# A change to a kernel

A Trainium2 kernel in raw Bass. Each change is traced through the code before it is run; then its result is given, and at the end why.

## The inputs

From the reference program:

~~~python
kernel_name = 'mk_flamingo_gated_d1_seqx_r4_53f67a'
~~~

The reference program's inputs, by name, type and shape:

~~~text
x: float32 [4, 512, 512]
itok_BxS_13_99985: int32 [4, 512]
ctx_2048: float32 [4, 512, 512]
g_xattn: float32 [1]
g_ffn: float32 [1]
L0_ffn_Wr: float32 [512, 8]
L0_ffn_br: float32 [8]
L0_ffn_Wd: float32 [8, 512, 16]
L0_ffn_bd: float32 [8, 16]
L0_ffn_Wu: float32 [8, 16, 512]
L0_ffn_bu: float32 [8, 512]
~~~

## The kernel

This version passes the check below. Parts that the changes do not touch are left out, as marked.

~~~python
import numpy as np
import concourse.bass as bass
from concourse import mybir
from contextlib import ExitStack
def kernel_body(
    nc: bass.Bass,
    x: bass.AP,
    tok: bass.AP,
    ctx_w: bass.AP,
    g_xattn: bass.AP,
    g_ffn: bass.AP,
    Wr: bass.AP,
    br: bass.AP,
    Wd: bass.AP,
    bd: bass.AP,
    Wu: bass.AP,
    bu: bass.AP,
    out: bass.AP,
):
    fp32, fp16 = mybir.dt.float32, mybir.dt.float16
    i32, u32 = mybir.dt.int32, mybir.dt.uint32
    ALU = mybir.AluOpType
    ACT = mybir.ActivationFunctionType
    AX = mybir.AxisListType
    P = 128
    B, S, D = x.shape
    N = B * S
    E = ctx_w.shape[0]
    KC = D // P
    C = N // P
    T = N // P
    NP = T + E - 1
    LATE = E - 1
    VOCAB = 25000
    PER_EXPERT = VOCAB // E
    EF, _, R = Wd.shape
    ER = EF * R
    HC = ER + EF
    BONUS = 3.0 * (1.0 - min(1 / 1250, 1.0))
    EPS = 1e-5
    WK = 10
    PK = 15
    SB = 127 + 63 + WK
    ONE_EXP = float(1 << 23)
# ... lines 45 to 47 left out
    with ctx:
        def sb(name, shape, dt=fp32):
            return ctx.enter_context(nc.sbuf_tensor(name, shape, dt))
        def pb(name, shape, dt=fp32):
            return ctx.enter_context(nc.psum_tensor(name, shape, dt))
        def sem(name):
            return ctx.enter_context(nc.semaphore(name))
        ident = sb("ident", [P, P])
        before = sb("before", [P, P])
        ones = sb("ones", [P, P])
        slot_no = sb("slot_no", [P, P])
# ... lines 59 to 130 left out
        Q = 32
# ... lines 132 to 144 left out
        out_coef = sb("out_coef", [P, 1])
        xs = sb("xs", [P, 2 * T, D])
        x1 = xs[:, T:2 * T, :]
        st1 = sb("st1", [P, 6])
        mv1 = sb("mv1", [P, 2])
        st2 = sb("st2", [P, 6])
        mv2 = sb("mv2", [P, 2])
        ve = sb("ve", [P, 2, T])
        rs = sb("rs", [P, 2, T])
# ... lines 154 to 164 left out
        h2T_lo = sb("h2T_lo", [P, KC, P], fp16)
        hid = sb("hid", [P, HC])
        top8 = sb("top8", [P, 8])
        arg8 = sb("arg8", [P, 8], u32)
        arg8f = sb("arg8f", [P, 8])
        gate_cell = sb("gate_cell", [P, 5])
        gap = sb("gap", [P, 1])
        half_tanh = sb("half_tanh", [P, 1])
        half_first = sb("half_first", [P, EF])
        half_second = sb("half_second", [P, EF])
        half_sum = sb("half_sum", [P, EF])
        half_dif = sb("half_dif", [P, EF])
        w8 = sb("w8", [P, EF])
        weighted = sb("weighted", [P, ER])
        w_rep = sb("w_rep", [P, 3, Q])
        wtT_hi = sb("wtT_hi", [P, P], fp16)
# ... lines 181 to 188 left out
        ps_wT = pb("ps_wT", [P, KC, P])
        ps_o = pb("ps_o", [P, D])
        s_tok = sem("s_tok")
        s_wload = [sem(f"s_wload{e}") for e in range(E)]
# ... lines 193 to 238 left out
        stats2 = sem("stats2")
        aggr2 = sem("aggr2")
        rstd2 = sem("rstd2")
        rs_step = sem("rs_step")
        normed2 = sem("normed2")
# ... lines 244 to 246 left out
        hid_mm = sem("hid_mm")
        hid_done = sem("hid_done")
        top_done = sem("top_done")
        arg_done = sem("arg_done")
        argf_done = sem("argf_done")
        gap_done = sem("gap_done")
        tanh_done = sem("tanh_done")
        halves_done = sem("halves_done")
        mix_done = sem("mix_done")
        w8_done = sem("w8_done")
        weighted_done = sem("weighted_done")
        wtT_done = sem("wtT_done")
        wtT_hi_done = sem("wtT_hi_done")
        wtT_lo_done = sem("wtT_lo_done")
        o_mm = sem("o_mm")
        out_done = sem("out_done")
        block = ctx.enter_context(nc.Block())
        def some(n, off, i):
            return 0 <= i + off < n
        def pipeline(eng, step, first, pairs, tiles):
            def work(i):
                return ([(some(NP, off, i), i + off == 0) for off in pairs]
                        + [(some(T, off, i), i + off == 0) for off in tiles])
            end = max(NP - min(pairs), T - min(tiles))
            while first < end:
                last = first + 1
                while last < end and work(last) == work(first):
                    last += 1
                if last == first + 1:
                    step(first, first)
                else:
                    odd = (last - first) % 2
                    if odd:
                        step(first, first)
                    with eng.Fori(0, (last - first) // 2) as n:
                        step(n * 2 + (first + odd), first)
                        step(n * 2 + (first + odd + 1), first)
                first = last
        def col(k):
            return bass.ds(k, 1)
        def flat(row):
            return row.rearrange("p o d -> p (o d)")
        def wait_last(eng, done, k):
            if not (isinstance(k, int) and k == 0):
                eng.wait_ge(done, k)
        AHEAD = 4
        w_banks = [[ps_pT, ps_y, ps_wT, ps_o], [ps_h2T, ps_pT, ps_y, ps_wT],
                   [ps_y, ps_h2T, ps_wT, ps_o], [ps_h2T, ps_wT, ps_o, ps_hid]]
        def w_bank(e, kc):
            bank = w_banks[e][kc]
            return bank[:, :, :].rearrange("p c q -> p (c q)") if len(bank.shape) == 3 else bank[:, :]
        def last_in_bank(e, kc):
            before_it = [n + 1 for n in range(e * KC + kc)
                         if w_banks[n // KC][n % KC] is w_banks[e][kc]]
            return before_it[-1] if before_it else 0
        @block.sync
        def _(sp):
            sp.dma_start(tok_i[:, :], tok.rearrange("b (q c) -> (b q) c", c=C)).then_inc(s_tok, 16)
            def load_weights(e):
                sp.dma_start(w_nat[:, e, :, :], ctx_w[e, :, :].rearrange("(c p) k -> p c k", p=P))\
                  .then_inc(s_wload[e], 16)
            load_weights(0)
            load_weights(1)
            load_weights(2)
            for t in range(T):
                sp.wait_ge(s_gather[t], 16)
                sp.sem_inc(x_in, 1)
                if t == 0:
                    sp.dma_start(gates_in[:, 0:1], g_xattn.rearrange("(a n) -> a n", a=1).to_broadcast([P, 1])).then_inc(s_gates_in, 16)
                    sp.dma_start(gates_in[:, 1:2], g_ffn.rearrange("(a n) -> a n", a=1).to_broadcast([P, 1])).then_inc(s_gates_in, 16)
                    load_weights(3)
                    sp.dma_start(b_in[:, 0:ER], bd.rearrange("(a e) r -> a (e r)", a=1).to_broadcast([P, ER])).then_inc(s_small, 16)
                    sp.dma_start(b_in[:, ER:HC], br.rearrange("(a e) -> a e", a=1).to_broadcast([P, EF])).then_inc(s_small, 16)
                    sp.dma_start(wr_nat[:, :, :], Wr.rearrange("(p c) e -> p c e", c=KC)).then_inc(s_small, 16)
                    sp.dma_start(wd_nat[:, :, :, :], Wd.rearrange("e (p c) r -> p e (c r)", c=KC)).then_inc(s_small, 16)
                    sp.dma_start(wu_nat[:, :], Wu.rearrange("e r d -> (e r) d")).then_inc(s_small, 16)
                    sp.wait_ge(s_const, 2)
                    for n in range(3):
                        sp.dma_start(bu_nat[n * Q:n * Q + EF, :], bu[:, :]).then_inc(s_small, 16)
            sp.wait_ge(s_scatter, 16 * T)
        @block.gpsimd
        def _(pool):
            g = nc.gpsimd
            g.memset(neg_half[:, :], -0.5).then_inc(s_pool, 1)
            g.memset(before[:, :], 1.0).then_inc(s_pool, 1)
            g.memset(ident[:, :], 0.0).then_inc(s_pool, 1)
            g.memset(ones[:, :], 1.0)
            pool.wait_ge(s_pool, 3)
            g.affine_select(out=ident[:, :], in_=ident[:, :], compare_op=ALU.not_equal, fill=1.0,
                            base=0, pattern=[[-1, P]], channel_multiplier=1)
            g.affine_select(out=before[:, :], in_=before[:, :], compare_op=ALU.is_gt, fill=0.0,
                            base=0, pattern=[[1, P]], channel_multiplier=-1)
            g.iota(row_id1[:, :], pattern=[[1, C]], base=1, channel_multiplier=C,
                   allow_small_or_imprecise_dtypes=True)
            g.iota(pair_no[:, :], pattern=[[1, NP]], base=0, channel_multiplier=0,
                   allow_small_or_imprecise_dtypes=True)
            g.iota(slot_no[:, :], pattern=[[1, P]], base=0, channel_multiplier=0,
                   allow_small_or_imprecise_dtypes=True).then_inc(s_const, 1)
            g.memset(bu_nat[:, :], 0.0)
            g.memset(w_rep[:, :, :], 0.0)
            g.memset(sq_parts[:, :], 0.0).then_inc(s_const, 1)
            pool.wait_ge(s_gather_rows, 1)
            def gather(t):
                if t < T:
                    g.indirect_dma_start(
                        out=xs[:, t, :], out_offset=None, in_=x_rows[:, :],
                        in_offset=bass.IndirectOffsetOnAxis(ap=rows_of[:, t:t + 1], axis=0),
                    ).then_inc(s_gather[t], 16)
            for t in range(AHEAD):
                gather(t)
            steps = [0]
            def then(ins):
                steps[0] += 1
                ins.then_inc(rs_step, 1)
                pool.wait_ge(rs_step, steps[0])
            def rstd(n, mv, k, done):
                then(g.tensor_scalar(ve[:, n, k:k + 1], mv[:, 1:2], EPS, None, ALU.add))
                then(g.tensor_tensor(rs[:, n, k:k + 1], ve[:, n, k:k + 1], neg_half[:, :], ALU.pow))
                g.tensor_scalar(mrs[:, n, k:k + 1], mv[:, 0:1], -1.0, rs[:, n, k:k + 1],
                                ALU.mult, ALU.mult).then_inc(done, 1)
            for i in range(-3, T + LATE + 3):
                if some(T, 3, i):
                    pool.wait_ge(aggr1, i + 4)
                    rstd(0, mv1, i + 3, rstd1)
                gather(i + 3 + AHEAD)
                k = i - 1 - LATE
                if 0 <= k < T:
                    pool.wait_ge(aggr2, k + 1)
                    rstd(1, mv2, k, rstd2)
                k = i - 3 - LATE
                if 0 <= k < T:
                    pool.wait_ge(out_done, k + 1)
                    g.indirect_dma_start(
                        out=out_rows[:, :],
                        out_offset=bass.IndirectOffsetOnAxis(ap=rows_of[:, k:k + 1], axis=0),
                        in_=x1[:, k, :], in_offset=None,
                    ).then_inc(s_scatter, 16)
        @block.tensor
        def _(pe):
            mm, tr = nc.tensor.matmul, nc.tensor.transpose
            def w_blocks(e, blocks=range(KC)):
                pe.wait_ge(s_wload[e], 16)
                for kc in blocks:
                    if last_in_bank(e, kc):
                        pe.wait_ge(s_wlo, last_in_bank(e, kc))
                    for c in range(KC):
                        last = tr(w_bank(e, kc)[:, c * P:(c + 1) * P],
                                  w_nat[:, e, c, kc * P:(kc + 1) * P], ident[:, :])
                    last.then_inc(s_wT, 1)
            def top_norms_T(e):
                pe.wait_ge(s_partsq, e + 1)
                if e:
                    pe.wait_ge(s_scale, e)
                tr(ps_hid[0:1, 0:P], part_sq[:, e:e + 1], ident[:, :]).then_inc(s_sqT, 1)
            def top_norm(e):
                pe.wait_ge(s_topsq, e + 1)
                mm(ps_hid[:, P:P + 1], ones[0:1, :], top_sq[:, e:e + 1],
                   start=True, stop=True).then_inc(s_topall, 1)
            pe.wait_ge(s_const, 1)
            pe.wait_ge(s_counts, 1)
            mm(ps_hid[:, 0:E], before[:, :], per_row[:, :], start=True, stop=True)
            mm(ps_hid[:, E:2 * E], ones[:, :], per_row[:, :], start=True, stop=True).then_inc(s_rows_mm, 1)
            w_blocks(0)
            pe.wait_ge(s_hot, 1)
            for c in range(C):
                last = mm(ps_hT[:, 0, 0:T], hot_slot[:, c, :], hot_tile[:, c, :],
                          start=(c == 0), stop=(c == C - 1))
            last.then_inc(s_rows_mm, 1)
# ... lines 415 to 424 left out
            def split_product(ps, lhs_hi, lhs_lo, e):
                for kc in range(KC):
                    hi = w_hi[:, bass.ds(e, 1), kc, :].rearrange("p e n -> p (e n)")
                    lo = w_lo[:, bass.ds(e, 1), kc, :].rearrange("p e n -> p (e n)")
                    mm(ps[:, :], lhs_hi[:, kc, :], hi, start=(kc == 0), stop=False)
                    mm(ps[:, :], lhs_hi[:, kc, :], lo, start=False, stop=False)
                    last = mm(ps[:, :], lhs_lo[:, kc, :], hi, start=False, stop=(kc == KC - 1))
                return last
            def expert_of(k):
                return pe.value_load(expert_i[0:1, col(k)], min_val=0, max_val=E - 1)
            def step(i, i0):
                e_last = expert_of(i - 1) if some(NP, -1, i0) else None
                e_now = expert_of(i) if some(NP, 0, i0) else None
                if some(T, -3 - LATE, i0):
                    k = i - 3 - LATE
                    pe.wait_ge(h2T_lo_done, k + 1)
                    wait_last(pe, hid_done, k)
                    for c in range(KC):
                        mm(ps_hid[:, 0:HC], h2T_hi[:, c, :], w_in_hi[:, c, :], start=(c == 0), stop=False)
                        mm(ps_hid[:, 0:HC], h2T_hi[:, c, :], w_in_lo[:, c, :], start=False, stop=False)
                        last = mm(ps_hid[:, 0:HC], h2T_lo[:, c, :], w_in_hi[:, c, :],
                                  start=False, stop=(c == KC - 1))
                    last.then_inc(hid_mm, 1)
                if some(T, -4 - LATE, i0):
                    k = i - 4 - LATE
                    pe.wait_ge(wtT_lo_done, k + 1)
                    wait_last(pe, out_done, k)
                    mm(ps_o[:, :], wtT_hi[:, :], wu_hi[:, :], start=True, stop=False)
                    mm(ps_o[:, :], wtT_hi[:, :], wu_lo[:, :], start=False, stop=False)
                    mm(ps_o[:, :], wtT_lo[:, :], wu_hi[:, :], start=False, stop=False)
                    mm(ps_o[:, :], gwT[:, :], bu3[:, :], start=False, stop=True).then_inc(o_mm, 1)
                if some(NP, -1, i0):
                    k = i - 1
                    pe.wait_ge(prod_done, k + 1)
                    for c in range(KC):
                        last = tr(ps_pT[:, c, :], prod[:, c * P:(c + 1) * P], ident[:, :])
                    last.then_inc(pT_done, 1)
                if some(NP, 0, i0):
                    k = i
                    if isinstance(i, int) and i < E:
                        pe.wait_ge(s_wlo, (i + 1) * KC)
                    pe.wait_ge(hT_lo_done, k + 1)
                    split_product(ps_a, hT_hi, hT_lo, e_now).then_inc(a_done, 1)
                if some(NP, 1, i0):
                    k = i + 1
                    pe.wait_ge(normed1, k + 1)
                    for c in range(KC):
                        last = tr(ps_hT[:, c, :], h[:, c * P:(c + 1) * P], ident[:, :])
                    last.then_inc(hT_done, 1)
                if some(T, -2 - LATE, i0):
                    k = i - 2 - LATE
                    pe.wait_ge(normed2, k + 1)
                    for c in range(KC):
                        last = tr(ps_h2T[:, c, :], h2[:, c, :], ident[:, :])
                    last.then_inc(h2T_done, 1)
                if some(T, -3 - LATE, i0):
                    k = i - 3 - LATE
                    pe.wait_ge(weighted_done, k + 1)
                    wait_last(pe, wtT_lo_done, k)
                    tr(ps_wT[:, 0, :], weighted[:, :], ident[:, :])
                    tr(ps_wT[0:Q3, 1, :], w_rep[:, :, :].rearrange("p a q -> p (a q)"),
                       ident[:, :]).then_inc(wtT_done, 1)
                if some(NP, -1, i0):
                    k = i - 1
                    pe.wait_ge(pT_lo_done, k + 1)
                    wait_last(pe, x1_done, k)
                    if isinstance(k, int) and k == 0:
                        pe.wait_ge(s_wlo, 2 * KC + 1)
                    split_product(ps_y, pT_hi, pT_lo, e_last).then_inc(y_done, 1)
            step(-1, -1)
            top_norms_T(2)
            w_blocks(1, range(1, KC))
            top_norm(2)
            pe.wait_ge(s_expert, 1)
            step(0, 0)
            w_blocks(2)
            step(1, 1)
            top_norms_T(3)
            w_blocks(3, range(0, KC - 1))
            top_norm(3)
            pe.wait_ge(s_scale, E)
            w_blocks(3, range(KC - 1, KC))
            step(2, 2)
            step(3, 3)
            pe.wait_ge(s_ffn_part, 1)
            mm(ps_hid[:, 0:2], ones[:, :], ffn_parts[:, :], start=True, stop=True).then_inc(s_ffn_tot, 1)
            step(4, 4)
            step(5, 5)
            pe.wait_ge(s_ffn_w, 1)
            pipeline(pe, step, 6, (-1, 0, 1), (-2 - LATE, -3 - LATE, -4 - LATE))
        @block.scalar
        def _(act):
            a = nc.scalar.activation
            def square_sums(e, blocks=range(KC)):
                act.wait_ge(s_wload[e], 16)
                for c in blocks:
                    act.wait_ge(s_sq, 1 + e * KC + c)
                    a(sq_act[:, :], w_nat[:, e, c, :], ACT.Square,
                      accum_out=row_sq[:, e, c:c + 1]).then_inc(s_sq, 1)
            def high_parts(e):
                act.wait_ge(s_scale, e + 1)
                for kc in range(KC):
                    act.wait_ge(s_wT, e * KC + kc + 1)
                    a(w_hi[:, e, kc, :], w_bank(e, kc), ACT.Copy, scale=s_w[:, e:e + 1]).then_inc(s_whi, 1)
            def ffn_squares():
                act.wait_ge(s_small, 16 * 8)
                act.wait_ge(s_sq, 1 + E * KC)
                parts = [(wd_nat[:, :, :, :], sq_act[:, :].rearrange("p (e c r) -> p e c r", c=KC, r=R), P),
                         (wr_nat[:, :, :], sq_act[:, 0:KC * EF].rearrange("p (c e) -> p c e", e=EF), P),
                         (b_in[0:1, :], sq_act[0:1, 0:HC], 1),
                         (wu_nat[:, :], sq_act[:, :], ER),
                         (bu_nat[0:EF, :], sq_act[0:EF, :], EF)]
                act.wait_ge(s_ffn_scale, 1)
                for n, (src, dst, rows) in enumerate(parts):
# ... lines 539 to 541 left out
            def ffn_high_parts():
                act.wait_ge(s_ffn_scale, 2)
                a(w_in_hi[:, :, 0:ER].rearrange("p c (e r) -> p e c r", r=R), wd_nat[:, :, :, :],
                  ACT.Copy, scale=s_ffn[:, 0:1])
                a(w_in_hi[:, :, ER:HC], wr_nat[:, :, :], ACT.Copy, scale=s_ffn[:, 0:1])
                a(wu_hi[:, :], wu_nat[:, :], ACT.Copy, scale=s_ffn[:, 1:2])
                a(bu3[:, :], bu_nat[:, :], ACT.Copy, scale=s_ffn[0:Q3, 1:2]).then_inc(s_ffn_hi, 1)
            def step(i, i0):
                if some(NP, -1, i0):
                    k = i - 1
                    act.wait_ge(pT_done, k + 1)
                    wait_last(act, y_done, k)
                    a(pT_hi[:, :, :], ps_pT[:, :, :], ACT.Copy).then_inc(pT_hi_done, 1)
                if some(T, -3 - LATE, i0):
                    k = i - 3 - LATE
                    act.wait_ge(gap_done, k + 1)
                    a(half_tanh[:, :], gap[:, :], ACT.Tanh, scale=half_inv[:, :]).then_inc(tanh_done, 1)
                if some(T, -2 - LATE, i0):
                    k = i - 2 - LATE
                    act.wait_ge(rstd2, k + 1)
                    wait_last(act, h2T_done, k)
                    a(h2[:, :, :], x1[:, col(k), :].rearrange("p o (q c) -> p c (o q)", c=KC),
                      ACT.Identity, bias=mrs[:, 1, col(k)], scale=rs[:, 1, col(k)]).then_inc(normed2, 1)
                if some(NP, 0, i0):
                    k = i
                    act.wait_ge(a_done, k + 1)
                    a(silu[:, :], ps_a[:, :], ACT.Silu, scale=inv_t[:, col(k)]).then_inc(silu_done, 1)
                if some(NP, 1, i0):
                    k = i + 1
                    act.wait_ge(hT_done, k + 1)
                    wait_last(act, a_done, k)
                    a(hT_hi[:, :, :], ps_hT[:, :, :], ACT.Copy).then_inc(hT_hi_done, 1)
                if some(T, -2 - LATE, i0):
                    k = i - 2 - LATE
                    act.wait_ge(h2T_done, k + 1)
                    wait_last(act, hid_mm, k)
                    a(h2T_hi[:, :, :], ps_h2T[:, :, :], ACT.Copy).then_inc(h2T_hi_done, 1)
                if some(T, -3 - LATE, i0):
                    k = i - 3 - LATE
                    act.wait_ge(wtT_done, k + 1)
                    wait_last(act, o_mm, k)
                    a(wtT_hi[:, :], ps_wT[:, 0, :], ACT.Copy)
                    a(gwT[:, :], ps_wT[0:Q3, 1, :], ACT.Copy).then_inc(wtT_hi_done, 1)
                if some(NP, 2, i0):
                    k = i + 2
                    tile = (0 if isinstance(k, int) and k == 0 else
                            act.value_load(pair_tile_i[0:1, col(k)], min_val=0, max_val=T - 1))
                    act.wait_ge(rstd1, k + 1 if some(T, 2, i0) else T)
                    wait_last(act, hT_done, k)
                    a(h[:, :], flat(xs[:, col(tile), :]), ACT.Identity,
                      bias=mrs[:, 0, col(tile)], scale=rs[:, 0, col(tile)]).then_inc(normed1, 1)
            act.wait_ge(s_pool, 1)
            a(sq_act[0:1, 0:1], neg_half[0:1, :], ACT.Silu).then_inc(s_sq, 1)
# ... lines 595 to 620 left out
        def _(dve):
            v = nc.vector
            steps = [0]
            def then(ins):
                steps[0] += 1
                ins.then_inc(s_route, 1)
                dve.wait_ge(s_route, steps[0])
# ... lines 628 to 634 left out
            then(last)
            then(v.tensor_tensor(member[:, :, :], ge[:, 0:E, :], ge[:, 1:E + 1, :], ALU.subtract))
            v.reduce_sum(per_row[:, :], member[:, :, :], axis=AX.X).then_inc(s_counts, 1)
            then(v.tensor_tensor_scan(run[:, :], member[:, :, :].rearrange("p e c -> p (e c)"),
                                      zeros[:, :], 0.0, ALU.add, ALU.add))
            then(v.tensor_copy(prev_end[:, 1:E],
                               run[:, :].rearrange("p (e c) -> p e c", c=C)[:, 0:E - 1, C - 1]))
            then(v.reduce_sum(token_e[:, :], ge[:, 1:E, :].rearrange("p e c -> p c e"), axis=AX.X))
            dve.wait_ge(s_const, 1)
            v.tensor_copy(slot_no16[:, :], slot_no[:, :])
            dve.wait_ge(s_rows_mm, 1)
            totals = ps_hid[:, E:2 * E]
            then(v.scalar_tensor_tensor(shift[:, :], ps_hid[:, 0:E], -1.0, prev_end[:, :],
                                        ALU.add, ALU.subtract))
            then(v.tensor_tensor(shift[:, :], shift[:, :], totals, ALU.subtract))
            then(v.tensor_tensor_scan(end_slot[:, :], totals, zeros[:, 0:E], 0.0, ALU.add, ALU.add))
            v.tensor_copy(start_i[:, :], end_slot[:, 0:E - 1])
            then(v.tensor_tensor(shift[:, :], shift[:, :], end_slot[:, :], ALU.add))
            v.tensor_scalar(start_i[:, :], start_i[:, :], 7, None, ALU.logical_shift_right)
            then(v.tensor_tensor(cand[:, :, :], run[:, :].rearrange("p (e c) -> p e c", c=C),
                                 shift[:, :].unsqueeze(2).to_broadcast([P, E, C]), ALU.add))
            v.tensor_copy(start_f[:, :], start_i[:, :])
            then(v.tensor_tensor(cand[:, :, :], cand[:, :, :], member[:, :, :], ALU.mult))
            v.tensor_tensor(first_pair[:, :], start_f[:, :], pair_no[:, 1:E], ALU.add)
            then(v.reduce_sum(slot1[:, :], cand[:, :, :].rearrange("p e c -> p c e"), axis=AX.X))
            then(v.tensor_copy(slot_i[:, :], slot1[:, :]))
# ... lines 661 to 664 left out
            v.tensor_tensor(hot_slot[:, :, :], in_tile_f[:, :].unsqueeze(2).to_broadcast([P, C, P]),
                            slot_no16[:, :].unsqueeze(1).to_broadcast([P, C, P]), ALU.is_equal)
            then(v.tensor_tensor(is_tile[:, :, :], tile_f[:, :].unsqueeze(2).to_broadcast([P, C, T]),
                                 pair_no[:, 0:T].unsqueeze(1).to_broadcast([P, C, T]), ALU.is_equal))
            v.tensor_tensor(hot_tile[:, :, :], is_tile[:, :, :],
                            row_id1[:, :].unsqueeze(2).to_broadcast([P, C, T]),
                            ALU.mult).then_inc(s_hot, 1)
            then(v.tensor_tensor(pair_f[:, :], tile_f[:, :], token_e[:, :], ALU.add))
            def top_rows(e):
                dve.wait_ge(s_sq, 1 + (e + 1) * KC)
                v.reduce_max(part_sq[:, e:e + 1], row_sq[:, e, :], axis=AX.X).then_inc(s_partsq, 1)
            def top_row(e):
                dve.wait_ge(s_sqT, e + 1)
                v.reduce_max(top_sq[:, e:e + 1], ps_hid[0:1, 0:P], axis=AX.X).then_inc(s_topsq, 1)
            def scale(e):
                dve.wait_ge(s_topall, e + 1)
                then(v.tensor_copy(top_all[:, e:e + 1], ps_hid[:, P:P + 1]))
                then(v.tensor_scalar(half_exp[:, e:e + 1], top_all[:, e:e + 1].bitcast(i32), 24, None,
                                     ALU.logical_shift_right))
                v.tensor_scalar(scale_w[:, e:e + 1], half_exp[:, e:e + 1], -ONE_EXP, SB * ONE_EXP,
                                ALU.mult, ALU.add).then_inc(s_scale, 1)
            def low_parts(e, blocks=range(KC)):
                for kc in blocks:
                    dve.wait_ge(s_whi, e * KC + kc + 1)
                    v.scalar_tensor_tensor(w_lo[:, e, kc, :], w_bank(e, kc), s_w[:, e:e + 1],
                                           w_hi[:, e, kc, :],
                                           ALU.mult, ALU.subtract).then_inc(s_wlo, 1)
            def row_numbers():
                dve.wait_ge(s_rows_mm, 2)
                v.tensor_scalar(rows_of[:, :], ps_hT[:, 0, 0:T], -1.0, None, ALU.add)\
                 .then_inc(s_gather_rows, 1)
            def hot_pairs():
                v.tensor_tensor(hot_pair[:, :, :], pair_f[:, :].unsqueeze(2).to_broadcast([P, C, NP]),
                                pair_no[:, :].unsqueeze(1).to_broadcast([P, C, NP]),
                                ALU.is_equal).then_inc(s_hot_pair, 1)
            def pairs_experts():
                for e in range(E - 1):
                    last = v.tensor_scalar(past[:, e, :], pair_no[:, :], first_pair[:, e:e + 1], None, ALU.is_ge)
                then(last)
                then(v.reduce_sum(expert_f[:, :], past[:, :, :].rearrange("p e t -> p t e"), axis=AX.X))
            def pairs_tiles():
                then(v.tensor_tensor(pair_tile[:, :], pair_no[:, :], expert_f[:, :], ALU.subtract))
                then(v.tensor_scalar(pair_tile[:, :], pair_tile[:, :], float(T - 1), None, ALU.min))
                v.tensor_copy(pair_tile_i[:, :], pair_tile[:, :])
                v.memset(again[:, 0:1], 0.0)
                then(v.tensor_tensor(again[:, 1:NP], pair_tile[:, 1:NP], pair_tile[:, 0:NP - 1], ALU.is_equal))
                then(v.scalar_tensor_tensor(source_f[:, :], again[:, :], float(T), pair_tile[:, :],
                                            ALU.mult, ALU.add))
                v.tensor_copy(source_i[:, :], source_f[:, :])
                dve.wait_ge(s_rows_mm, 3)
# ... lines 715 to 717 left out
            def tables(p0, p1):
                cols, seen = slice(p0, p1), min(p1, E)
                then(v.tensor_copy(half_exp_f[:, 0:seen], half_exp[:, 0:seen]))
                for e in range(seen):
                    last = v.tensor_scalar(exp_of[:, e, cols], expert_f[:, cols], float(e),
                                           half_exp_f[:, e:e + 1], ALU.is_equal, ALU.mult)
                then(last)
                then(v.reduce_sum(exp_t[:, cols], exp_of[:, 0:seen, cols].rearrange("p e t -> p t e"),
                                  axis=AX.X))
                v.tensor_scalar(prod_bits[:, cols], exp_t[:, cols], -ONE_EXP, (SB - PK) * ONE_EXP,
                                ALU.mult, ALU.add)
                then(v.tensor_scalar(inv_bits[:, cols], exp_t[:, cols], ONE_EXP, (254 - SB) * ONE_EXP,
                                     ALU.mult, ALU.add))
                then(v.tensor_tensor(inv2[:, cols], inv_t[:, cols], inv_t[:, cols], ALU.mult))
                then(v.tensor_tensor(inv3[:, cols], inv2[:, cols], inv_t[:, cols], ALU.mult))
# ... lines 733 to 738 left out
            def router_bias():
                dve.wait_ge(s_small, 16 * 8)
                v.tensor_scalar(b_in[:, ER:HC], b_in[:, ER:HC], BONUS, None, ALU.add)\
                 .then_inc(s_ffn_scale, 1)
            def ffn_scales():
                dve.wait_ge(s_ffn_sq, 5)
                then(v.reduce_sum(ffn_parts[:, 0:1], sq_parts[:, 0:3], axis=AX.X))
                then(v.tensor_scalar(ffn_parts[0:1, 0:1], ffn_parts[0:1, 0:1], 1.0, None, ALU.add))
                v.reduce_sum(ffn_parts[:, 1:2], sq_parts[:, 3:5], axis=AX.X).then_inc(s_ffn_part, 1)
                dve.wait_ge(s_ffn_tot, 1)
                then(v.tensor_copy(ffn_tot[:, :], ps_hid[:, 0:2]))
                then(v.tensor_scalar(ffn_half[:, :], ffn_tot[:, :].bitcast(i32), 24, None,
                                     ALU.logical_shift_right))
                then(v.tensor_scalar(ffn_inv_bits[:, :], ffn_half[:, :], ONE_EXP, (254 - SB) * ONE_EXP,
                                     ALU.mult, ALU.add))
                then(v.tensor_scalar(ffn_bits[:, :], ffn_half[:, :], -ONE_EXP, SB * ONE_EXP,
                                     ALU.mult, ALU.add))
                then(v.tensor_tensor(inv_both[:, :], s_ffn_inv[:, 0:1], s_ffn_inv[:, 1:2], ALU.mult))
                then(v.tensor_tensor(out_coef[:, :], inv_both[:, :], gates[:, 1:2], ALU.mult))
                v.tensor_scalar(half_inv[:, :], s_ffn_inv[:, 0:1], 0.5, None, ALU.mult)\
                 .then_inc(s_ffn_scale, 1)
            def ffn_low_parts():
                v.tensor_scalar(b_s[:, :], b_in[:, :], s_ffn[:, 0:1], None, ALU.mult)
                dve.wait_ge(s_ffn_hi, 1)
                for c in range(KC):
                    v.scalar_tensor_tensor(w_in_lo[:, c, 0:ER].rearrange("p (e r) -> p e r", r=R),
                                           wd_nat[:, :, c, :], s_ffn[:, 0:1],
                                           w_in_hi[:, c, 0:ER].rearrange("p (e r) -> p e r", r=R),
                                           ALU.mult, ALU.subtract)
                v.scalar_tensor_tensor(w_in_lo[:, :, ER:HC], wr_nat[:, :, :], s_ffn[:, 0:1],
                                       w_in_hi[:, :, ER:HC], ALU.mult, ALU.subtract)
                v.scalar_tensor_tensor(wu_lo[:, :], wu_nat[:, :], s_ffn[:, 1:2], wu_hi[:, :],
                                       ALU.mult, ALU.subtract)
                low = slice(2 * Q, 2 * Q + EF)
                v.scalar_tensor_tensor(bu3[low, :], bu_nat[low, :], s_ffn[low, 1:2], bu3[low, :],
                                       ALU.mult, ALU.subtract).then_inc(s_ffn_w, 1)
            def gate(n):
                v.memset(gate_cell[:, n:n + 1], 0.0)
            def statistics1(k):
                dve.wait_ge(x_in, k + 1)
                wait_last(dve, aggr1, k)
                gate(0)
                v.bn_stats(st1[:, :], xs[:, col(k), :].rearrange("p o d -> p (o d)")).then_inc(stats1, 1)
                dve.wait_ge(stats1, k + 1)
                wait_last(dve, rstd1, k)
                gate(1)
                v.bn_aggr(mv1[:, :], st1[:, :]).then_inc(aggr1, 1)
            def hT_low(k):
                dve.wait_ge(hT_hi_done, k + 1)
                v.tensor_tensor(hT_lo[:, :, :], ps_hT[:, :, :], hT_hi[:, :, :],
                                ALU.subtract).then_inc(hT_lo_done, 1)
            def step(i, i0):
                if some(NP, -1, i0):
                    k = i - 1
                    dve.wait_ge(pT_hi_done, k + 1)
                    v.tensor_tensor(pT_lo[:, :, :], ps_pT[:, :, :], pT_hi[:, :, :],
                                    ALU.subtract).then_inc(pT_lo_done, 1)
                if some(T, -3 - LATE, i0):
                    k = i - 3 - LATE
                    dve.wait_ge(tanh_done, k + 1)
                    dve.wait_ge(mix_done, k + 1)
                    wait_last(dve, wtT_done, k)
                    v.scalar_tensor_tensor(w8[:, :], half_dif[:, :], half_tanh[:, :], half_sum[:, :],
                                           ALU.mult, ALU.add).then_inc(w8_done, 1)
                    dve.wait_ge(w8_done, k + 1)
                    v.scalar_tensor_tensor(
                        weighted[:, :].rearrange("p (e r) -> p e r", r=R),
                        hid[:, 0:ER].rearrange("p (e r) -> p e r", r=R), 0.0,
                        w8[:, :].unsqueeze(2).to_broadcast([P, EF, R]), ALU.max, ALU.mult)
                    v.tensor_scalar(w_rep[:, :, 0:EF], w8[:, :].unsqueeze(1).to_broadcast([P, 3, EF]),
                                    s_ffn[:, 0:1], None, ALU.mult).then_inc(weighted_done, 1)
                if some(T, 3, i0):
                    statistics1(i + 3)
                if some(NP, 0, i0):
                    k = i
                    dve.wait_ge(silu_done, k + 1)
                    v.scalar_tensor_tensor(prod[:, :], ps_a[:, :], prod_t[:, col(k)], silu[:, :],
                                           ALU.mult, ALU.mult).then_inc(prod_done, 1)
                if some(NP, 1, i0):
                    hT_low(i + 1)
                if some(T, -2 - LATE, i0):
                    k = i - 2 - LATE
                    dve.wait_ge(h2T_hi_done, k + 1)
                    v.tensor_tensor(h2T_lo[:, :, :], ps_h2T[:, :, :], h2T_hi[:, :, :],
                                    ALU.subtract).then_inc(h2T_lo_done, 1)
                if some(T, -3 - LATE, i0):
                    k = i - 3 - LATE
                    dve.wait_ge(wtT_hi_done, k + 1)
                    v.tensor_tensor(wtT_lo[:, :], ps_wT[:, 0, :], wtT_hi[:, :], ALU.subtract)
                    v.tensor_tensor(gwT[Q:Q + EF, :], ps_wT[Q:Q + EF, 1, :], gwT[Q:Q + EF, :],
                                    ALU.subtract).then_inc(wtT_lo_done, 1)
                if some(NP, -1, i0):
                    k = i - 1
                    tile = dve.value_load(pair_tile_i[0:1, col(k)], min_val=0, max_val=T - 1)
                    source = dve.value_load(source_i[0:1, col(k)], min_val=0, max_val=2 * T - 1)
                    dve.wait_ge(y_done, k + 1)
                    wait_last(dve, x1_done, k)
                    v.scalar_tensor_tensor(flat(x1[:, col(tile), :]), ps_y[:, :], y_t[:, col(k)],
                                           flat(xs[:, col(source), :]),
                                           ALU.mult, ALU.add).then_inc(x1_done, 1)
                if some(T, -1 - LATE, i0):
                    k = i - 1 - LATE
                    dve.wait_ge(x1_done, i)
                    wait_last(dve, aggr2, k)
                    gate(2)
                    v.bn_stats(st2[:, :], flat(x1[:, col(k), :])).then_inc(stats2, 1)
                    dve.wait_ge(stats2, k + 1)
                    wait_last(dve, rstd2, k)
                    gate(3)
                    v.bn_aggr(mv2[:, :], st2[:, :]).then_inc(aggr2, 1)
                if some(T, -2 - LATE, i0):
                    k = i - 2 - LATE
                    dve.wait_ge(hid_mm, k + 1)
                    wait_last(dve, weighted_done, k)
                    v.tensor_tensor(hid[:, :], ps_hid[:, 0:HC], b_s[:, :], ALU.add).then_inc(hid_done, 1)
                    dve.wait_ge(hid_done, k + 1)
                    gate(4)
                    v.max(top8[:, :], hid[:, ER:HC]).then_inc(top_done, 1)
                    dve.wait_ge(top_done, k + 1)
                    v.tensor_tensor(gap[:, :], top8[:, 0:1], top8[:, 1:2], ALU.subtract).then_inc(gap_done, 1)
                    v.max_index(arg8[:, :], top8[:, :], hid[:, ER:HC]).then_inc(arg_done, 1)
                    dve.wait_ge(arg_done, k + 1)
                    v.tensor_copy(arg8f[:, :], arg8[:, :]).then_inc(argf_done, 1)
                    dve.wait_ge(argf_done, k + 1)
                    v.tensor_scalar(half_first[:, :], slot_no[:, 0:EF], arg8f[:, 0:1], 0.5,
                                    ALU.is_equal, ALU.mult)
                    v.tensor_scalar(half_second[:, :], slot_no[:, 0:EF], arg8f[:, 1:2], 0.5,
                                    ALU.is_equal, ALU.mult).then_inc(halves_done, 1)
                    dve.wait_ge(halves_done, k + 1)
                    v.tensor_tensor(half_sum[:, :], half_first[:, :], half_second[:, :], ALU.add)
                    v.tensor_tensor(half_dif[:, :], half_first[:, :], half_second[:, :],
                                    ALU.subtract).then_inc(mix_done, 1)
                if some(T, -3 - LATE, i0):
                    k = i - 3 - LATE
                    row = flat(x1[:, col(k), :])
                    dve.wait_ge(o_mm, k + 1)
                    v.scalar_tensor_tensor(row, ps_o[:, :], out_coef[:, :], row,
                                           ALU.mult, ALU.add).then_inc(out_done, 1)
            top_rows(0)
            row_numbers()
            hot_pairs()
            top_row(0)
            top_rows(1)
            pairs_experts()
            scale(0)
            top_row(1)
            statistics1(0)
            scale(1)
            low_parts(0, range(0, 2))
            pairs_tiles()
            statistics1(1)
            top_rows(2)
            low_parts(0, range(2, KC))
            top_row(2)
            hT_low(0)
            statistics1(2)
            scale(2)
            tables(0, 3)
            low_parts(1)
            step(0, 0)
            top_rows(3)
            low_parts(2)
            step(1, 1)
            top_row(3)
            scale(3)
            low_parts(3)
            tables(3, NP)
            router_bias()
            step(2, 2)
            step(3, 3)
            ffn_scales()
            step(4, 4)
            ffn_low_parts()
            pipeline(dve, step, 5, (-1, 0, 1), (3, -1 - LATE, -2 - LATE, -3 - LATE))
_INS = ['x', 'itok_BxS_13_99985', 'ctx_2048', 'g_xattn', 'g_ffn', 'L0_ffn_Wr', 'L0_ffn_br',
        'L0_ffn_Wd', 'L0_ffn_bd', 'L0_ffn_Wu', 'L0_ffn_bu']
_OUTS = [((4, 512, 512), 'float32')]
def kernel(**inputs):
    import numpy as _np
    import concourse.bacc as _bacc
    from concourse import mybir as _mybir
    from concourse.bass_utils import run_bass_kernel_spmd as _run
    nc = _bacc.Bacc("TRN2", target_bir_lowering=False, num_devices=1)
    arrays, args = {}, []
    for name in _INS:
        a = _np.ascontiguousarray(inputs[name])
        arrays[f"in_{name}_dram"] = a
        args.append(nc.dram_tensor(f"in_{name}_dram", a.shape, _mybir.dt.from_np(a.dtype), kind="ExternalInput").ap())
    for i, (shape, dtype) in enumerate(_OUTS):
        dt = _mybir.dt.from_np(_np.dtype(dtype))
        args.append(nc.dram_tensor(f"out_{i}_dram", shape, dt, kind="ExternalOutput").ap())
    kernel_body(nc, *args)
    r = _run(nc, [arrays], core_ids=[0])
    got = tuple(r.results[0][f"out_{i}_dram"] for i in range(len(_OUTS)))
    return got[0]
~~~

## The check

Each version is built for the chip and then run in the instruction-level simulator with its race detector on. The run must end, and the outputs must be finite and agree with the reference within bounds. A version can fail by a data race, a semaphore race, a deadlock, NaN or inf, wrong values, a read of memory that it has not written, or a refusal by the build. The simulator fills memory that was never written with NaN and refuses most reads of bytes that still belong to an earlier tile.

## Change 1, to the kernel above

~~~diff
--- before.py
+++ after.py
@@ -312,9 +312,11 @@
                 sp.wait_ge(s_gather[t], 16)
                 sp.sem_inc(x_in, 1)
                 if t == 0:
+                    load_weights(3)
+                if t == 1:
                     sp.dma_start(gates_in[:, 0:1], g_xattn.rearrange("(a n) -> a n", a=1).to_broadcast([P, 1])).then_inc(s_gates_in, 16)
                     sp.dma_start(gates_in[:, 1:2], g_ffn.rearrange("(a n) -> a n", a=1).to_broadcast([P, 1])).then_inc(s_gates_in, 16)
-                    load_weights(3)
+                if t == AHEAD - 1:
                     sp.dma_start(b_in[:, 0:ER], bd.rearrange("(a e) r -> a (e r)", a=1).to_broadcast([P, ER])).then_inc(s_small, 16)
                     sp.dma_start(b_in[:, ER:HC], br.rearrange("(a e) -> a e", a=1).to_broadcast([P, EF])).then_inc(s_small, 16)
                     sp.dma_start(wr_nat[:, :, :], Wr.rearrange("(p c) e -> p c e", c=KC)).then_inc(s_small, 16)
@@ -364,16 +366,27 @@
                 then(g.tensor_tensor(rs[:, n, k:k + 1], ve[:, n, k:k + 1], neg_half[:, :], ALU.pow))
                 g.tensor_scalar(mrs[:, n, k:k + 1], mv[:, 0:1], -1.0, rs[:, n, k:k + 1],
                                 ALU.mult, ALU.mult).then_inc(done, 1)
-            for i in range(-3, T + LATE + 3):
+            def choice(k):
+                pool.wait_ge(arg_done, k + 1)
+                then(g.tensor_copy(arg8f[:, :], arg8[:, :]))
+                if k:
+                    pool.wait_ge(w8_done, k)
+                g.tensor_scalar(half_first[:, :], slot_no[:, 0:EF], arg8f[:, 0:1], 0.5,
+                                ALU.is_equal, ALU.mult)
+                then(g.tensor_scalar(half_second[:, :], slot_no[:, 0:EF], arg8f[:, 1:2], 0.5,
+                                     ALU.is_equal, ALU.mult))
+                g.tensor_tensor(half_sum[:, :], half_first[:, :], half_second[:, :], ALU.add)
+                g.tensor_tensor(half_dif[:, :], half_first[:, :], half_second[:, :],
+                                ALU.subtract).then_inc(mix_done, 1)
+            for i in range(-3, T + LATE + 4):
+                k = i - 3 - LATE
+                if 0 <= k < T:
+                    choice(k)
                 if some(T, 3, i):
                     pool.wait_ge(aggr1, i + 4)
                     rstd(0, mv1, i + 3, rstd1)
                 gather(i + 3 + AHEAD)
-                k = i - 1 - LATE
-                if 0 <= k < T:
-                    pool.wait_ge(aggr2, k + 1)
-                    rstd(1, mv2, k, rstd2)
-                k = i - 3 - LATE
+                k = i - 4 - LATE
                 if 0 <= k < T:
                     pool.wait_ge(out_done, k + 1)
                     g.indirect_dma_start(
@@ -381,6 +394,10 @@
                         out_offset=bass.IndirectOffsetOnAxis(ap=rows_of[:, k:k + 1], axis=0),
                         in_=x1[:, k, :], in_offset=None,
                     ).then_inc(s_scatter, 16)
+                k = i - 1 - LATE
+                if 0 <= k < T:
+                    pool.wait_ge(aggr2, k + 1)
+                    rstd(1, mv2, k, rstd2)
         @block.tensor
         def _(pe):
             mm, tr = nc.tensor.matmul, nc.tensor.transpose
@@ -788,11 +805,28 @@
                 v.tensor_tensor(hT_lo[:, :, :], ps_hT[:, :, :], hT_hi[:, :, :],
                                 ALU.subtract).then_inc(hT_lo_done, 1)
             def step(i, i0):
+                if some(T, -4 - LATE, i0):
+                    k = i - 4 - LATE
+                    row = flat(x1[:, col(k), :])
+                    dve.wait_ge(o_mm, k + 1)
+                    v.scalar_tensor_tensor(row, ps_o[:, :], out_coef[:, :], row,
+                                           ALU.mult, ALU.add).then_inc(out_done, 1)
+                if some(T, -3 - LATE, i0):
+                    k = i - 3 - LATE
+                    dve.wait_ge(hid_done, k + 1)
+                    gate(4)
+                    v.max(top8[:, :], hid[:, ER:HC]).then_inc(top_done, 1)
+                    dve.wait_ge(top_done, k + 1)
+                    wait_last(dve, mix_done, k)
+                    v.tensor_tensor(gap[:, :], top8[:, 0:1], top8[:, 1:2], ALU.subtract).then_inc(gap_done, 1)
+                    v.max_index(arg8[:, :], top8[:, :], hid[:, ER:HC]).then_inc(arg_done, 1)
                 if some(NP, -1, i0):
                     k = i - 1
                     dve.wait_ge(pT_hi_done, k + 1)
                     v.tensor_tensor(pT_lo[:, :, :], ps_pT[:, :, :], pT_hi[:, :, :],
                                     ALU.subtract).then_inc(pT_lo_done, 1)
+                if some(T, 3, i0):
+                    statistics1(i + 3)
                 if some(T, -3 - LATE, i0):
                     k = i - 3 - LATE
                     dve.wait_ge(tanh_done, k + 1)
@@ -807,8 +841,6 @@
                         w8[:, :].unsqueeze(2).to_broadcast([P, EF, R]), ALU.max, ALU.mult)
                     v.tensor_scalar(w_rep[:, :, 0:EF], w8[:, :].unsqueeze(1).to_broadcast([P, 3, EF]),
                                     s_ffn[:, 0:1], None, ALU.mult).then_inc(weighted_done, 1)
-                if some(T, 3, i0):
-                    statistics1(i + 3)
                 if some(NP, 0, i0):
                     k = i
                     dve.wait_ge(silu_done, k + 1)
@@ -851,29 +883,6 @@
                     dve.wait_ge(hid_mm, k + 1)
                     wait_last(dve, weighted_done, k)
                     v.tensor_tensor(hid[:, :], ps_hid[:, 0:HC], b_s[:, :], ALU.add).then_inc(hid_done, 1)
-                    dve.wait_ge(hid_done, k + 1)
-                    gate(4)
-                    v.max(top8[:, :], hid[:, ER:HC]).then_inc(top_done, 1)
-                    dve.wait_ge(top_done, k + 1)
-                    v.tensor_tensor(gap[:, :], top8[:, 0:1], top8[:, 1:2], ALU.subtract).then_inc(gap_done, 1)
-                    v.max_index(arg8[:, :], top8[:, :], hid[:, ER:HC]).then_inc(arg_done, 1)
-                    dve.wait_ge(arg_done, k + 1)
-                    v.tensor_copy(arg8f[:, :], arg8[:, :]).then_inc(argf_done, 1)
-                    dve.wait_ge(argf_done, k + 1)
-                    v.tensor_scalar(half_first[:, :], slot_no[:, 0:EF], arg8f[:, 0:1], 0.5,
-                                    ALU.is_equal, ALU.mult)
-                    v.tensor_scalar(half_second[:, :], slot_no[:, 0:EF], arg8f[:, 1:2], 0.5,
-                                    ALU.is_equal, ALU.mult).then_inc(halves_done, 1)
-                    dve.wait_ge(halves_done, k + 1)
-                    v.tensor_tensor(half_sum[:, :], half_first[:, :], half_second[:, :], ALU.add)
-                    v.tensor_tensor(half_dif[:, :], half_first[:, :], half_second[:, :],
-                                    ALU.subtract).then_inc(mix_done, 1)
-                if some(T, -3 - LATE, i0):
-                    k = i - 3 - LATE
-                    row = flat(x1[:, col(k), :])
-                    dve.wait_ge(o_mm, k + 1)
-                    v.scalar_tensor_tensor(row, ps_o[:, :], out_coef[:, :], row,
-                                           ALU.mult, ALU.add).then_inc(out_done, 1)
             top_rows(0)
             row_numbers()
             hot_pairs()
@@ -909,7 +918,7 @@
             ffn_scales()
             step(4, 4)
             ffn_low_parts()
-            pipeline(dve, step, 5, (-1, 0, 1), (3, -1 - LATE, -2 - LATE, -3 - LATE))
+            pipeline(dve, step, 5, (-1, 0, 1), (3, -1 - LATE, -2 - LATE, -3 - LATE, -4 - LATE))
 _INS = ['x', 'itok_BxS_13_99985', 'ctx_2048', 'g_xattn', 'g_ffn', 'L0_ffn_Wr', 'L0_ffn_br',
         'L0_ffn_Wd', 'L0_ffn_bd', 'L0_ffn_Wu', 'L0_ffn_bu']
 _OUTS = [((4, 512, 512), 'float32')]
~~~

### Trace

1. The diff, hunk by hunk.
 - Sync: `load_weights(3)` stays at t=0, the gate loads move to t=1, and the eight `s_small` loads with `sp.wait_ge(s_const, 2)` move to t=AHEAD-1=3.
 - Pool: new `choice(k)` touches arg8, arg8f, half_first, half_second, half_sum, half_dif; semaphores arg_done, w8_done, mix_done, rs_step. The loop end becomes T+LATE+4, the scatter moves to k=i-4-LATE, and rstd2 moves after the scatter.
 - DVE `step`: the out update moves to the front with k=i-4-LATE. max/gap/max_index move to k=i-3-LATE near the front, `statistics1` moves before w8, and the old router tail is removed.
 - DVE `pipeline` gets the tile offset -4-LATE.

2. Numbers: N=2048, T=16, E=4, LATE=3, NP=19, KC=4, AHEAD=4. In step i, out handles k=i-7 and the router handles k=i-6.

3. Sync. Can the later loads starve a consumer? Pool issues gathers 0..3 before its loop (`for t in range(AHEAD): gather(t)`), so `s_gather[3]` needs only s_gather_rows. `s_const` reaches 2 before those gathers. `s_small` still gets 2+3+3=8 increments of 16, matching `16 * 8`, and `s_gates_in` still gets two. `sp.sem_inc(x_in, 1)` for t=3 precedes the moved loads. None of them depends on a consumer of its own data. The exact place of the gates consumer is in left-out lines, but the producer is unconditional.

4. Pool loop bounds. i runs -3..22. choice covers i=6..21 (k 0..15), scatter i=7..22 (k 0..15), rstd2 i=4..19. All 16 scatters exist, so `s_scatter, 16 * T` is met. Gather t=i+7 is still issued at iteration i, four iterations before `statistics1` needs it.

5. DVE bounds. The pipeline end is max(20, 16+7)=23, so step(22) runs with out for k=15. PE already listed -4-LATE and issues o_mm 16 in its step 22. The added offset makes `work(7)` distinct, so k=0 of out is a literal step, and i=6 remains one for the router. `wait_last(dve, mix_done, k)` is therefore skipped only at i=6. The next group is 8..12: one odd step, then two double trips.

6. Deadlock question at a middle trip, i=10.
 - DVE front: o_mm≥4 comes from the start of PE step 10, which needs wtT_lo_done≥4 (DVE step 9, k=3) and out_done≥3 (DVE step 9, k=2). Both exist before it.
 - hid_done≥5 comes from the tail of DVE step 9 (k=4), which waits hid_mm≥5 from PE step 10. PE gets there after h2T_lo_done≥5, set earlier in DVE step 9.
 - mix_done≥4 before gap: Pool choice(3), iteration 9, which needs arg_done≥4 from DVE step 9 and w8_done≥3 from DVE step 8.
 - ACT in step 10 first gives pT_hi, then tanh for k=4, waiting gap_done≥5 from the DVE front. pT_hi does not need tanh, so DVE passes its pT_lo.
 - `statistics1(13)` waits rstd1≥13, from Pool iteration 9. That needs only DVE step 9 values.
 - DVE then waits mix_done≥5: Pool choice(4), the first item of iteration 10. It needs Pool iteration 9 complete: aggr1≥13 (DVE step 9), out_done≥3 (step 9), aggr2≥6 (step 9, k=5). It also needs arg_done≥5 (this step's front) and w8_done≥4 (step 9).
 - ACT h2 for k=5 needs rstd2≥6, Pool iteration 9's last item, again dependent on DVE step 9 only.
 - PE wtT for k=4 waits weighted_done≥5, now available. DVE's later h2T_lo, wtT_lo and y waits then follow in unchanged order.
 No edge points back to a later item, so there is no cycle.

7. First and last trips. In steps 0..4 no router or out item exists, and `statistics1` still sits after pT_lo and before prod, so the order there is unchanged. Step 6: hid_done≥1 from step 5, arg_done 1, choice(0) without the w8 wait. Step 21: router k=15 and out k=14. Step 22: o_mm≥16, then Pool iteration 22 scatters 15.

8. Arg8 across engines. Could max_index(k) overwrite arg8 while Pool copies k-1? `wait_last(dve, mix_done, k)` comes before it, and Pool raises mix_done k after the waited copy. The RAW direction has `pool.wait_ge(arg_done, k + 1)`.

9. Top8 and gap. The next max overwrites top8 while the previous gap and max_index may be reading, and the mix_done wait comes after max this time. However, the previous step already waited `mix_done, k + 1`, which carries arg_done, and `tanh_done, k + 1`, which carries gap_done. Gap's WAR against ACT's tanh is covered by the same tanh wait. max to gap/max_index has top_done.

10. Hid. The tail of step i writes hid for k=i-5, and the readers max, max_index and weighted serve k=i-6. The mix_done wait covers max_index, and `wait_last(dve, weighted_done, k)` covers weighted. The next front's read waits hid_done, so the same-engine RAW that DRAIN does not protect is closed. ps_hid is rewritten only after hid_done.

11. Half buffers on Pool. half_sum and half_dif for k may not change before w8 of k-1 has read them: `pool.wait_ge(w8_done, k)` closes that. It also implies mix_done≥k, so the earlier half_dif finished reading half_first and half_second. The arg8f copy comes before that wait, but its former readers ended with `then(half_second)`. Core k keeps its own 16 partitions in every one of these instructions, so no Q7 core reads another's output; the Trainium skill's GPSIMD warning concerns a different core's partitions. Each RAW has an rs_step wait: copy to half_first, half_second to half_sum. half_first has no increment of its own, but it sits ahead of half_second on Pool's queue, which the skill calls strict FIFO per core, with each core on its own lanes.

12. Slot_no on Pool: written by Pool's iota with s_const. Pool later waits `s_gather_rows`, raised by DVE after its s_const wait, so the write is ordered before choice.

13. Legality. All choice operands are SBUF, none PSUM. tensor_scalar with a [P,1] fp32 pointer and an immediate matches the form rstd uses on Pool. The u32 to fp32 copy holds small indices, exact below 2^24. Values equal the old DVE results.

14. Out update. At step i it rewrites x1 tile i-7. Statistics read it in step i-3 and ACT's h2 in step i-2; o_mm follows both through normed2, h2T, hid and weighted. The last pair for that tile is at most (i-7)+3, finished long before (`x1_done, i` preceded the statistics). ps_o is protected by PE's `wait_last(pe, out_done, k)`. The scatter waits out_done k+1.

15. Semaphores. mix_done now has only Pool as incrementer, arg_done only DVE, and rs_step is counted by one Python list on Pool. argf_done and halves_done have neither waits nor increments. No wait is met by mixed increments.

16. Weighing: no fault was found on any printed path. The riskiest new access is Pool reading arg8 while DVE's next max_index writes it, closed by `wait_last(dve, mix_done, k)`; its partner, half_sum reuse, is closed by `pool.wait_ge(w8_done, k)`. The forecast is that the version passes.

Verdict before the run: it passes the check (chance of passing: 90 in 100).

### Result

The version passed the check.

## Why change 1 passed

A near version deadlocked:

~~~text
DeadlockException: Deadlock detected!
simulate(): machine quiescent with 30 timeline(s) still parked — deadlock:
  core 0 I-1470: parked on SemWait { wait: SyncWait { sync_type: semaphore, id: 184, ant_name: Some("weighted_done"), wait_mode: sem_ge_imm, wait_value: Some(1), wait_reg: None }, receive_overhead_ns: 29 }
  core 0 I-234: parked on SemWait { wait: SyncWait { sync_type: semaphore, id: 167, ant_name: Some("aggr2"), wait_mode: sem_ge_imm, wait_value: Some(3), wait_reg: None }, receive_overhead_ns: 35 }
[cut]
~~~

From that version to this one:

~~~diff
--- before.py
+++ after.py
@@ -380,15 +380,11 @@
                                 ALU.subtract).then_inc(mix_done, 1)
             for i in range(-3, T + LATE + 4):
+                k = i - 3 - LATE
+                if 0 <= k < T:
+                    choice(k)
                 if some(T, 3, i):
                     pool.wait_ge(aggr1, i + 4)
                     rstd(0, mv1, i + 3, rstd1)
                 gather(i + 3 + AHEAD)
-                k = i - 1 - LATE
-                if 0 <= k < T:
-                    pool.wait_ge(aggr2, k + 1)
-                    rstd(1, mv2, k, rstd2)
-                k = i - 3 - LATE
-                if 0 <= k < T:
-                    choice(k)
                 k = i - 4 - LATE
                 if 0 <= k < T:
@@ -399,4 +395,8 @@
                         in_=x1[:, k, :], in_offset=None,
                     ).then_inc(s_scatter, 16)
+                k = i - 1 - LATE
+                if 0 <= k < T:
+                    pool.wait_ge(aggr2, k + 1)
+                    rstd(1, mv2, k, rstd2)
         @block.tensor
         def _(pe):
~~~

The rule comes from the code. Each engine issues its waits in program order, so Pool must produce what DVE's step i needs without first waiting for something later in that same step.

The fragile place is step 6. DVE raises `arg_done` to 1, then stops at `dve.wait_ge(mix_done, k + 1)` with k=0. `aggr2` for tile 2 comes near the end of the same step.

In the near version, Pool's iteration 6 ran `rstd(1, mv2, k, rstd2)` for k = 6-1-3 = 2 before `choice(0)`. It therefore waited for `aggr2` 3 while DVE waited for `mix_done` 1. The message shows `aggr2` with wait value 3, which fits Pool at that line, and `weighted_done` with value 1, which fits PE waiting for DVE's first `weighted`. The `mix_done` wait itself is not in the printed part of the message; it is likely among the cut ones.

In this version `choice(k)` opens the iteration. Before it, iteration 5 needs only `aggr1` 9 and `aggr2` 2, both from DVE step 5 or earlier. The wait for `aggr2` 3 now follows `choice(0)`, so DVE gets `mix_done` 1 and goes on to raise it. The simulator run shows that the order completes; a chip run is not run.

The trace in hindsight. The forecast was right. Step 6 decided it: it makes `choice(4)` "the first item of iteration 10" and traces all of Pool's iteration 9 back to DVE step 9, including `aggr2≥6`. That is the place where the near version breaks. It is worked for i=10 only; step 7 gives trip 6 its `arg_done` side but does not test `aggr2` 3 there, though the same offsets hold.



Step 16 ranks the `arg8` reuse as the main risk, while the near run points to Pool's item order. Step 3 leaves the gates consumer to left-out lines and says so. The pass settles the doubts about a cycle and the moved loads in the simulator; it settles nothing about the chip.

To carry over. When work moves from one engine to another inside a software pipeline, check at its first trip that the receiving engine does not wait, ahead of that work, for a value the other engine produces only after consuming its result.
